# A change to a kernel

A Trainium2 kernel in raw Bass for eight cores. Each change is traced through the code before it is run; then its result is given, and at the end why.

## The inputs

From the reference program:

~~~python
kernel_name = 'mk_prb_d1_jaxref_2048_7d9f79'
def setup_inputs(seed: int = 0):
    np.random.seed(seed)
    _w = jnp.asarray
    def _L0_attn_setup():
        import jax, jax.numpy as jnp
        import numpy as np
        C = 8.0
        B, S, D = (4, 4096, 2048)
        key = jax.random.key(seed)
        k1, k2, k3, k4 = jax.random.split(key, 4)
        x = jax.random.normal(k1, (B, S, D), dtype=jnp.float32)
        std = 1.0 / np.sqrt(D)
        Wa = jax.random.normal(k2, (D, D), dtype=jnp.float32) * std
        Wx = jax.random.normal(k3, (D, D), dtype=jnp.float32) * std
        ba = jnp.zeros((D,), dtype=jnp.float32)
        bx = jnp.zeros((D,), dtype=jnp.float32)
        u = jax.random.uniform(k4, (D,), minval=0.9, maxval=0.999, dtype=jnp.float32)
        Lam = -jnp.log(u ** (-1.0 / C) - 1.0)
        return {'x': x, 'Wa': Wa, 'Wx': Wx, 'ba': ba, 'bx': bx, 'Lam': Lam}
    _L0_attn_in = _L0_attn_setup()
    def _L0_ffn_setup():
        import jax, jax.numpy as jnp
        import numpy as np
        RANK = 64
        SCALING = 1.0 / RANK
        TEMPERATURE = 1.0
        key = jax.random.key(seed)
        k_x, k_a, k_b, k_w = jax.random.split(key, 4)
        B_, S, D = (4, 2048, 2048)
        E, R, O = (8, RANK, 2048)
        x = jax.random.normal(k_x, (B_, S, D), dtype=jnp.float32)
        A = jax.random.normal(k_a, (E, R, D), dtype=jnp.float32) * (1.0 / np.sqrt(D))
        Bw = jax.random.normal(k_b, (E, O, R), dtype=jnp.float32) * 0.02
        Wr = jax.random.normal(k_w, (E, D), dtype=jnp.float32) * (1.0 / np.sqrt(D))
        br = jnp.zeros((E,), dtype=jnp.float32)
        return {'x': x, 'A': A, 'B': Bw, 'Wr': Wr, 'br': br}
    _L0_ffn_in = _L0_ffn_setup()
    _d = {
        "L0_attn_x": _L0_attn_in["x"],
        "L0_attn_Wa": _L0_attn_in["Wa"],
        "L0_attn_Wx": _L0_attn_in["Wx"],
        "L0_attn_ba": _L0_attn_in["ba"],
        "L0_attn_bx": _L0_attn_in["bx"],
        "L0_attn_Lam": _L0_attn_in["Lam"],
        "L0_ffn_A": _L0_ffn_in["A"],
        "L0_ffn_B": _L0_ffn_in["B"],
        "L0_ffn_Wr": _L0_ffn_in["Wr"],
        "L0_ffn_br": _L0_ffn_in["br"],
    }
    _x0 = _d["L0_attn_x"]
    _d["L0_attn_x"] = jax.random.normal(jax.random.fold_in(jax.random.key(seed), 1), (8, 2048, 2048), dtype=_x0.dtype)
    del _x0
    return _d
~~~

## The kernel

This version passes the check below. Parts that the changes do not touch are left out, as marked.

~~~python
import numpy as np
from contextlib import ExitStack
import concourse.bass as bass
import concourse.mybir as mybir
from concourse.bass_utils import run_bass_kernel_spmd
F32 = mybir.dt.float32
BF16 = mybir.dt.bfloat16
F16 = mybir.dt.float16
AF = mybir.ActivationFunctionType
ALU = mybir.AluOpType
AX = mybir.AxisListType.X
S = 2048
D = 2048
EPS = 1e-5
XS = 128.0
class Sem:
# ... lines 17 to 21 left out
    def up(self, *key, by=1):
        self.n += by
        self.at[key] = self.n
        return self.h
    def __getitem__(self, key):
        key = key if isinstance(key, tuple) else (key,)
# ... lines 28 to 32 left out
    def wait_ge(self, *marks):
        for sem, v in marks:
            if self.met.get(id(sem), 0) < v:
                self.met[id(sem)] = v
                self.e.wait_ge(sem.h, v)
# ... lines 38 to 42 left out
SOURCE = {"P1": "A11", "P2": "A12", "P6": "S2", "P5": "S1", "P7": "S3",
          "P3": "S4", "P4": "A22"}
XD, WB, YB0 = 16, 6, 7
# ... lines 46 to 70 left out
ITEMS = items()
NP = len(ITEMS)
AT = {it: q for q, it in enumerate(ITEMS)}
def roles():
    out = {}
    r = {"S1": 4, "A11": 5, "A21": 0, "S2": 1, "A12": 2, "A22": 3}
    for c in range(2):
        out[c, -2] = {"A11": WB, "A12": r["S1"], "A21": r["S2"], "A22": r["A12"]}
        out[c, -1] = {"A11": r["A11"], "A12": r["A21"], "A21": r["A22"], "A22": YB0}
        for u in EU:
            e = out[c, u]
            e["S1"], e["S2"] = e["A22"], e["A11"]
        r = {"A11": r["A11"], "A12": r["S2"], "A21": r["A22"], "A22": r["S1"],
             "S1": r["A21"], "S2": r["A12"]}
        for u in range(UNITS):
            out[c, u] = r
            if u < UNITS - 1:
                r = {"A11": r["S1"], "A12": r["A11"], "A21": r["A21"],
                     "A22": r["S2"], "S1": r["A12"], "S2": r["A22"]}
    for p in out.values():
# ... lines 91 to 96 stand in the diff
    before, after = {}, {}
    def put(where, q, *step):
        where.setdefault(q, []).append(step)
    for c in range(2):
        put(before, AT[c, -1, "P7"], "router", c, 0)
        put(before, AT[c, -1, "P3"], "gates", c, 0)
        put(before, AT[c, -2, "P4"], "router", c, 1)
# ... lines 104 to 120 left out
        for kt in range(8):
# ... lines 122 to 137 left out
def plan():
    steps = []
    add = steps.append
    before, after = extras()
    def item(q):
        add(("combine", q + LA + 1))
        steps.extend(before.get(q, ()))
        add(("product", q))
        add(("prep", q + LA))
# ... lines 147 to 155 stand in the diff
    for u in EU:
# ... lines 157 to 189 stand in the diff
        if kt == 3:
            add(("prep", 3))
            add(("post", 0))
        if kt == 5:
            add(("prep", 4))
            add(("post", 1))
    add(("product", 3))
# ... lines 197 to 224 stand in the diff
    nc = bass.Bass("TRN2", target_bir_lowering=False)
    def din(name, shape, dt=F32):
        return nc.dram_tensor(name, shape, dt, kind="ExternalInput").ap()
    xin = din("x", [S, D])
    xT = din("xT", [D, S])
# ... lines 230 to 243 left out
    def sem(name):
        return Sem(top.enter_context(nc.semaphore(name)), name, marks, known)
    def sb(name, shape, dt=F32):
        return top.enter_context(nc.sbuf_tensor(name, shape, dt))
    ident = sb("identf", [128, 128])
    ones = sb("onesf", [128, 128])
# ... lines 250 to 255 left out
    epsb = sb("epsb", [128, 2])
    wrhl = sb("wrhl", [128, 512], BF16)
    car = sb("car", [128, 16])
    st6 = sb("st6", [128, 24])
    mv = sb("mv", [128, 16])
    sd = sb("sd", [128, 8])
    rs = sb("rs", [128, 8])
# ... lines 263 to 274 left out
    xs = [sb(f"xs{j}", [128, 8192], F16) for j in range(7)]
# ... lines 276 to 281 left out
    bank = [top.enter_context(nc.psum_tensor(f"pb{j}", [128, 512], F32))
            for j in range(8)]
    cst_in = sem("cst_in")
    wr_in = sem("wr_in")
    id_in = sem("id_in")
# ... lines 287 to 292 stand in the diff
    slot_in = [[sem(f"slot_in{j}_{h}") for h in range(2)] for j in range(7)]
    bt_in = [sem(f"bt_in{j}") for j in range(2)]
    hg_in = [sem(f"hg_in{j}") for j in range(NR)]
    hg_out = [sem(f"hg_out{j}") for j in range(2)]
    y_out = [sem(f"y_out{j}") for j in range(4)]
    pe_stat, pe_made, pe_spread, pe_gate, pe_prod, pe_y = (
        sem(n) for n in ("pe_stat", "pe_made", "pe_spread", "pe_gate", "pe_prod", "pe_y"))
    act_x, act_g, act_w, act_r = (sem(n) for n in ("act_x", "act_g", "act_w", "act_r"))
    pool_x, pool_g, pool_w = (sem(n) for n in ("pool_x", "pool_g", "pool_w"))
    dve_s, dve_x, dve_g, dve_w, dve_r = (
        sem(n) for n in ("dve_s", "dve_x", "dve_g", "dve_w", "dve_r"))
    steps = plan()
    def ks(kt):
        return slice(kt * 128, kt * 128 + 128)
# ... lines 307 to 310 left out
    def xc(j, kt, lo=False):
# ... lines 312 to 315 left out
    def source(tb, n):
        return ch[n][:] if tb else x32(1 if n < 8 else 3, n % 8)
    wb = [w[:] for w in wf] + [aux[:], btb[:].bitcast(F32)]
    auxh = [half(aux, o) for o in range(2)]
    T = [half(pa, i) for i in range(5)]
    BMT = T[0]
    DIAG = [[pa[:, 512 + 512 * w + 128 * i:640 + 512 * w + 128 * i] for i in range(4)]
# ... lines 323 to 325 left out
        "p (s w n) -> p s w n", s=2, w=2) for i in range(2)]
    sign16 = T[4].bitcast(BF16)
# ... lines 328 to 333 stand in the diff
    AB, IB, SB = [ch[j] for j in (2, 3, 4, 5)], [ch[j] for j in (6, 6, 7, 8)], ch[9:13]
    HT = {(0, 0): T[0], (1, 0): T[1], (0, 1): T[2], (1, 1): T[3], (2, 1): ch[6][:],
          (3, 1): ch[7][:], (2, 0): ch[8][:], (3, 0): ch[9][:]}
    LG, GX = (ch[10], ch[11]), (ch[12], ch[13])
    SG = [ch[14][:].bitcast(BF16), ch[15][:].bitcast(BF16)]
    def rt(c, hp, blk):
        j = blk if c or hp == 7 else blk % 2
        return (ch[14][:], ch[15][:], T[3], T[4])[j], rt_in[j]
# ... lines 342 to 352 left out
    def tiles(first, step, n=2):
# ... lines 354 to 357 left out
    def split_source(m):
        first, slots = SPLITS[m]
# ... lines 360 to 366 left out
    def g4b(t):
        return bass.AP(t, 0, [[4, 128], [1, 4], [0, 8]])
    def g4s(t, o):
        return bass.AP(t, o, [[32, 128], [8, 4]])
# ... lines 371 to 373 left out
    def split_of(c, j, kt):
        if c:
# ... lines 376 to 383 stand in the diff
                6: (source(1, kt + 8), dve_x["norm", 1, kt + 8]),
                5: (source(1, kt), dve_x["first T1", kt]), 1: (source(1, kt), dve_x["first T2", kt])}[j]
# ... lines 386 to 394 left out
    def weight_source(c, u, name):
        src = SOURCE[name]
# ... lines 397 to 401 left out
    def sync_program(sync):
        q = Eng(sync)
        def load(c, u, name, key=None):
# ... lines 405 to 416 left out
        def prep(i):
# ... lines 418 to 456 left out
        def post(i):
# ... lines 458 to 486 left out
        for step in steps:
            k, a = step[0], step[1:]
            if k == "constants":
                sync.dma_start(ones[:], on_d).then_inc(cst_in.up("ones", by=16), 16)
            elif k == "x load":
# ... lines 492 to 497 stand in the diff
                s, m = a
                hh, kt, slots = s // 8, s % 8, SPLITS[m][1]
                q.wait_ge(act_x["pair", s, m], pool_x["pair", s, m])
                for n, j in enumerate(slots):
                    sync.dma_start(xd[j, :, kt, :, hh * 256:hh * 256 + 256],
                                   PAIR[m % 2][:, n]).then_inc(
                        pair_out[m % 2][n].up(s, m, by=16), 16)
            elif k == "reload":
# ... lines 506 to 508 left out
                if h == 1 and j in (0, 4, 5, 6):
                    q.wait_ge(dve_r["row", 0, j, 7])
                sync.dma_start(xs[j][:, h * 4096:h * 4096 + 4096],
                               xd[j, :, h * 4:h * 4 + 4].rearrange("p k w n -> p (k w n)")
                               ).then_inc(slot_in[j][h].up(j, by=16), 16)
# ... lines 514 to 522 left out
            elif k == "prep":
                prep(*a)
            elif k == "post":
                post(*a)
# ... lines 527 to 529 left out
    def tensor_program(tensor):
        q = Eng(tensor)
        def router(c, tb):
# ... lines 533 to 539 stand in the diff
                q.wait_ge(*split_of(c, j, kt % 8))
                for lo in (False, True):
                    g = n % 4
                    mm = tensor.matmul(bank[RB[tb]][32 * g:32 * g + 32, :],
                                       wrhl[:, kt * 32:kt * 32 + 32], xc(j, kt % 8, lo),
                                       start=(n < 4 and not lo), stop=(n >= len(parts) - 4 and lo),
                                       skip_group_check=True, tile_position=(0, 32 * g))
            mm.then_inc(pe_gate.up("router", c, tb), 1)
        def y(i):
# ... lines 549 to 552 left out
            for o in range(2):
# ... lines 554 to 556 left out
                for tb in range(2):
# ... lines 558 to 564 left out
                    for n, (w, m) in enumerate(((bh, mh), (bh, ml), (bl, mh))):
                        mm = tensor.matmul(bank[YB[blk]][:], w, m,
                                           start=(kb == 0 and n == 0), stop=(kb == 3 and n == 2),
                                           skip_group_check=True)
# ... lines 569 to 594 left out
        def product(i):
# ... lines 596 to 610 left out
            for kt in range(8):
                q.wait_ge(*split_of(c, j, kt))
                for n, (w, lo_x) in enumerate(((hi, False), (hi, True), (lo, False))):
                    mm = tensor.matmul(bank[b][:], w[:, ks(kt)], xc(j, kt, lo_x),
                                       start=(start and kt == 0 and n == 0),
                                       stop=(stop and kt == 7 and n == 2),
                                       skip_group_check=True)
            mm.then_inc(pe_prod.up(i), 1)
        made, earlier_made = 0, {}
# ... lines 620 to 637 stand in the diff
                if made < 3:
                    q.wait_ge(dve_x["norm", 1, 15], dve_x["signs"])
                else:
                    q.wait_ge(*earlier_made[made % 3])
                j, plus, minus = MADE[name]
                for src, sign in ((plus, 1), (minus, -1)):
                    q.wait_ge(*split_of(0, src, kt))
                    for lo in (False, True):
                        mm = tensor.matmul(bank[b][:], SIGN[sign], xc(src, kt, lo),
                                           start=(sign == 1 and not lo),
                                           stop=(sign == -1 and lo), skip_group_check=True)
                mm.then_inc(pe_made.up(name, kt), 1)
                earlier_made[made % 3] = split_of(0, j, kt)
                made += 1
            elif k == "spread":
                hh, w = a
                q.wait_ge(dve_x["diagonals", hh], cst_in["ones"])
                if w:
                    q.wait_ge(act_x["spread", hh])
                else:
                    q.wait_ge(dve_x["n", 7] if hh else dve_r["add", 0, -2, "P3"])
                for i in range(4):
                    mm = tensor.matmul(bank[SCB][:, ks(i)], ones[:], DIAG[w][i],
                                       start=True, stop=True, skip_group_check=True)
                mm.then_inc(pe_spread.up(hh, w), 1)
            elif k == "router":
                router(*a)
            elif k == "gates":
# ... lines 666 to 669 left out
                for j in range(4):
                    mm = tensor.matmul(bank[GB[tb]][:, j * 8:j * 8 + 8], LG[tb][:, ks(j)],
                                       selr[:], start=True, stop=True, skip_group_check=True)
                mm.then_inc(pe_gate.up("logits", c, tb), 1)
            elif k == "gated":
# ... lines 675 to 677 left out
                for j in range(4):
                    mm = tensor.matmul(bank[GB[n % 2]][:, ks(j)], GX[n % 2][:, ks(j)], ident[:],
                                       start=True, stop=True, skip_group_check=True)
                mm.then_inc(pe_gate.up("rows", c, n), 1)
            elif k == "product":
                product(*a)
    def scalar_program(scalar):
        q = Eng(scalar)
        def split(j, kt, src):
            scalar.activation(xc(j, kt), src, AF.Copy).then_inc(
                act_x.up("hi", j, kt), 1)
        def sig(c, u, blk, src, bias, ht):
            dst = (IB if u % 2 else AB)[blk]
            scalar.activation(dst[:], src, AF.Sigmoid, bias=bias[:, ht:ht + 1],
                              scale=1.0 / XS).then_inc(act_r.up("sig", c, u, blk), 1)
        def copy(i):
            c, u, name = ITEMS[i]
            q.wait_ge(pe_prod[i])
            if u < 0:
                e = u + 2
                dst = {"P1": T[e], "P6": T[2 + e], "P7": ch[6 + e][:], "P4": ch[8 + e][:]}[name]
                if c and name == "P6" and e:
                    q.wait_ge(dve_r["out", 0, 7, 2])
                elif c and name == "P7":
                    q.wait_ge(dve_r["scan", 0, 7, 1 + e])
# ... lines 703 to 709 stand in the diff
                dst = dst[:]
                if v >= 0:
# ... lines 712 to 714 left out
            scalar.activation(dst, bank[u % 2][:], AF.Copy).then_inc(
                act_r.up("copy", c, u, name), 1)
        def post(i):
# ... lines 718 to 723 left out
            bias = bx if isx else ba
            h1, h2 = hp, hp + 8
            if not isx and name == "P2":
                q.wait_ge(dve_r["add", c, u, "P2"], id_in["ident"])
# ... lines 728 to 737 left out
            if isx and name == "P6":
                for blk in range(4):
                    q.wait_ge(act_r["square", c, hp, blk])
                    scalar.activation(SB[blk][:], SB[blk][:], AF.Sqrt, scale=-1.0,
                                      bias=1.0).then_inc(act_r.up("root", c, hp, blk), 1)
# ... lines 743 to 767 left out
            if not isx and name == "P4":
                for blk, ht in ((0, h1), (3, h2), (1, h1), (2, h2)):
                    q.wait_ge(act_r["sig", c, u, blk], act_x["decay"])
                    scalar.activation(AB[blk][:], AB[blk][:], AF.Exp,
                                      scale=cng[:, ht:ht + 1]).then_inc(
# ... lines 773 to 782 left out
        for step in steps:
            k, a = step[0], step[1:]
            if k == "constants":
                scalar.dma_start(T[4][:, 0:128], wr_d).then_inc(wr_in.up("wr", by=16), 16)
                for t, d, name in ((lam, lam_d, 0), (selr, sel_d, 0), (brb, brb_d, 0),
                                   (ba, ba_d, 0), (bx, bx_d, 0), (ident, id_d, "ident")):
                    scalar.dma_start(t[:], d).then_inc(id_in.up(name, by=16), 16)
                q.wait_ge(id_in["ident"])
                scalar.activation(cng[:], lam[:], AF.Exp, scale=-1.0).then_inc(act_x.up("e"), 1)
                q.wait_ge(act_x["e"])
                scalar.activation(lam[:], cng[:], AF.Ln, bias=1.0).then_inc(act_x.up("ln"), 1)
                q.wait_ge(act_x["ln"])
                scalar.activation(cng[:], lam[:], AF.Copy, scale=-8.0).then_inc(
# ... lines 796 to 819 stand in the diff
                j, kt = a
                src, mark = split_tile(j, kt)
                q.wait_ge(mark)
                if j == 1:
                    q.wait_ge(*split_of(0, 0, kt))
                split(j, kt, src)
            elif k == "made":
# ... lines 827 to 829 left out
                if name == "X3":
                    q.wait_ge(*split_of(0, 4, kt))
# ... lines 832 to 838 stand in the diff
                                      AF.Sqrt, bias=epsb[:, 0:1]).then_inc(act_x.up("sd", hh), 1)
            elif k == "spread":
                hh, w = a
                if w == 0:
# ... lines 843 to 845 left out
                    scalar.activation(BMT, bank[SCB][:], AF.Copy).then_inc(
                        act_x.up("spread", hh), 1)
# ... lines 848 to 854 stand in the diff
                    q.wait_ge(pe_made["X3", 7])
                row = 1024 + n // 4 * 128
                scalar.dma_start(T[n % 5], xin[row:row + 128, n % 4 * 512:n % 4 * 512 + 512]
                               ).then_inc(st_in[n % 5].up("later", n, by=16), 16)
            elif k == "land":
# ... lines 860 to 866 left out
                for tb in range(2):
                    col = 1024 + tb * 512 + hh * 256
                    src = xT[:, col:col + 256].rearrange("(h k p) n -> k p h n", h=2, k=8)
                    scalar.dma_start(tiles(2 * tb, 1), src[kt]).then_inc(
# ... lines 871 to 879 left out
            elif k == "router":
                c, tb = a
                q.wait_ge(pe_gate["router", c, tb])
# ... lines 883 to 889 stand in the diff
                q.wait_ge(dve_g["ls", *a])
                scalar.activation(g_ex[:], g_ls[:], AF.Exp).then_inc(act_g.up("exp", *a), 1)
            elif k == "gated":
# ... lines 893 to 896 left out
                if n >= 2:
                    q.wait_ge(hg_out[n % 2][c, n - 2])
# ... lines 899 to 905 stand in the diff
                o = hgd[c, kb].rearrange("p (w t n) -> p w t n", w=2, t=2)[:, :, tb, :]
                scalar.dma_start(o, sg.rearrange("p (w n) -> p w n", w=2)).then_inc(
                    hg_out[n % 2].up(c, n, by=16), 16)
            elif k == "prep":
                i = a[0]
                if i >= NP:
# ... lines 912 to 915 left out
                if name[0] == "H":
                    kb = int(name[1])
                    q.wait_ge(*[hg_out[m % 2][c, m] for m in range(8) if GATED[m][1] == kb])
# ... lines 919 to 924 stand in the diff
            elif k == "post":
                post(*a)
    def vector_program(vector):
        q = Eng(vector)
        def add(i):
            c, u, name = ITEMS[i]
            if u < 0:
                e = u + 2
                t = {"P2": T[e], "P7": ch[6 + e][:], "P3": T[2 + e]}[name]
                q.wait_ge(pe_prod[AT[c, u, "P5"] if name == "P7" else i],
                          act_r["copy", c, u, {"P2": "P1", "P7": "P7", "P3": "P6"}[name]])
                vector.tensor_tensor(t, t, bank[2 + e][:], ALU.add).then_inc(
                    dve_r.up("add", c, u, name), 1)
                return
            isx = u % 2
            s, b, blk = {"P2": (S1B, C_, 0), "P7": (S1B, C_, 3), "P3": (S2B, C_, 1)}[name]
            dst = (IB if isx else AB)[blk]
            hp = u // 2
            q.wait_ge(pe_prod[AT[c, u, "P5"] if name == "P7" else i],
                      act_r["copy", c, u, {"P2": "P1", "P7": "P7", "P3": "P6"}[name]])
            if isx and hp == 0:
                q.wait_ge(*gating_done(c))
            if isx and name == "P3":
                q.wait_ge(dve_r["scan", c, hp, 0])
            elif hp > 0 or c:
                q.wait_ge(dve_r["scan", *before(c, hp), 1 if isx and name == "P2" else blk])
            vector.tensor_tensor(dst[:], s[:], bank[b][:], ALU.add).then_inc(
                dve_r.up("add", c, u, name), 1)
# ... lines 953 to 975 left out
        def scan(c, hp, blk):
            row, tb = blk // 2, blk % 2
# ... lines 978 to 1008 left out
        def post(i):
# ... lines 1010 to 1047 left out
            vector.tensor_tensor(wb[r["S1"]], wb[r["A21"]], wb[r["A22"]], ALU.add).then_inc(
                dve_w.up("S1", c, u), 1)
# ... lines 1050 to 1052 left out
            vector.tensor_tensor(wb[r["S3"]], wb[r["A11"]], wb[r["A21"]], ALU.subtract).then_inc(
                dve_w.up("S3", c, u), 1)
        def combine(i):
# ... lines 1056 to 1060 left out
            if name == "P6":
# ... lines 1062 to 1076 left out
                q.wait_ge(dve_w["S1", c, u], wb_in[r["A11"]]["A11", c, u])
# ... lines 1078 to 1085 left out
        def build(s, kk):
            if kk == 0:
                hh = s // 8
                q.wait_ge(land_in[0]["land", s], land_in[1]["land", s], act_x["spread", hh])
# ... lines 1090 to 1092 left out
                vector.tensor_tensor(all_tiles, all_tiles, all_scales, ALU.mult).then_inc(
                    dve_x.up("n", s), 1)
            elif kk == 2:
                q.wait_ge(dve_x["n", s], act_x["pair", s, 0], pool_x["pair", s, 0])
                vector.tensor_tensor(tiles(0, 2), tiles(2, 1), tiles(0, 2), ALU.subtract
                                     ).then_inc(dve_x.up("T1 T3", s), 1)
                q.wait_ge(dve_x["T1 T3", s], act_x["pair", s, 1], pool_x["pair", s, 1])
                vector.tensor_tensor(LT[3], LT[3], LT[0], ALU.subtract).then_inc(
                    dve_x.up("T2", s), 1)
# ... lines 1102 to 1115 stand in the diff
            if k == "constants":
                vector.memset(epsb[:, 0:1], EPS).then_inc(dve_x.up("eps0"), 1)
                vector.memset(epsb[:, 1:2], EPS / XS ** 2).then_inc(dve_x.up("eps"), 1)
                vector.memset(wrhl[:], 0.0).then_inc(dve_x.up("router zero"), 1)
                q.wait_ge(id_in["ident"])
                vector.tensor_copy(SIGN[1], ident[:]).then_inc(dve_x.up("sign"), 1)
                vector.tensor_scalar(SIGN[-1], ident[:], -1.0, None, ALU.mult).then_inc(
                    dve_x.up("signs"), 1)
                q.wait_ge(wr_in["wr"], act_x["router"])
                vector.tensor_tensor(wr_view(8), wr_src, wr_view(0), ALU.subtract).then_inc(
# ... lines 1126 to 1144 stand in the diff
            elif k == "split" and a[0] == 6 and a[1] % 2:
                kt = a[1]
                q.wait_ge(act_x["hi", 6, kt])
                vector.tensor_tensor(xc(6, kt, True), source(1, kt + 8), xc(6, kt), ALU.subtract
                                     ).then_inc(dve_x.up("lo", 6, kt), 1)
            elif k == "T1":
                kt = a[0]
                q.wait_ge(dve_x["norm", 1, kt], dve_x["norm", 0, kt])
                vector.tensor_tensor(source(1, kt), source(1, kt), source(0, kt), ALU.subtract
                                     ).then_inc(dve_x.up("first T1", kt), 1)
            elif k == "T2":
                kt = a[0]
                q.wait_ge(dve_x["norm", 1, kt + 8], *split_of(0, 5, kt))
                vector.tensor_tensor(source(1, kt), source(1, kt + 8), source(1, kt), ALU.subtract
                                     ).then_inc(dve_x.up("first T2", kt), 1)
            elif k == "made":
                name, kt = a
                j = MADE[name][0]
                q.wait_ge(pe_made[name, kt], act_x["hi", j, kt])
                if name == "X3":
                    q.wait_ge(*split_of(0, 4, kt))
                vector.tensor_tensor(xc(j, kt, True), bank[TMPB[made % 3]][:], xc(j, kt),
                                     ALU.subtract).then_inc(dve_x.up("lo", j, kt), 1)
                made += 1
# ... lines 1169 to 1175 stand in the diff
                    q.wait_ge(*[done["pair", 7, m] for m in (2, 3) for done in (act_x, pool_x)])
                else:
                    q.wait_ge(act_x["sd", 1])
                    vector.reciprocal(rs[:], sd[:]).then_inc(dve_x.up("rs"), 1)
                for i in range(4):
                    o = 4 * hh + 8 * (i // 2) + 2 * (i % 2)
                    vector.tensor_scalar(DIAG[0][i], ident[:], mv[:, o:o + 1], float(D),
                                         ALU.mult, ALU.mult).then_inc(
                        dve_x.up("mean diagonal", hh, i), 1)
                q.wait_ge(dve_x["rs"])
                for i in range(4):
                    vector.tensor_scalar(DIAG[1][i], ident[:], rs[:, 4 * hh + i:4 * hh + i + 1],
                                         XS * D, ALU.mult, ALU.mult).then_inc(
# ... lines 1189 to 1193 left out
            elif k == "rows":
                c, n = a
                tb, kb = GATED[n]
                gv = bass.AP(g_g[tb], 2 * kb, [[32, 128], [8, 4], [1, 2], [0, 64]])
                q.wait_ge(dve_g["gates", c, tb])
                if n > 1:
                    q.wait_ge(pe_gate["rows", c, n - 2])
# ... lines 1201 to 1207 stand in the diff
                c, n = a
                tb, kb = GATED[n]
                u, name = ((-2, "P2"), (-1, "P2"), (-2, "P3"), (-1, "P3"), (-2, "P4"), (-1, "P4"),
                           (-2, "P7"), (-1, "P7"))[n]
                q.wait_ge(act_r["copy", c, u, "P4"] if name == "P4" else dve_r["add", c, u, name])
# ... lines 1213 to 1220 stand in the diff
            elif k == "post":
                post(*a)
    def gates(vector, q, c, tb):
        gb = GB[tb]
        q.wait_ge(pe_gate["logits", c, tb], id_in["ident"])
        vector.scalar_tensor_tensor(g_lt[:], bank[gb][:, 0:32], 1.0 / XS, brb[:], ALU.mult,
# ... lines 1227 to 1235 left out
        vector.reciprocal(g_rc[:], g_sm[:]).then_inc(dve_g.up("rc", c, tb), 1)
        q.wait_ge(dve_g["rc", c, tb])
        vector.tensor_tensor(g4(g_pr), g4(g_ex), g4b(g_rc), ALU.mult).then_inc(
# ... lines 1239 to 1254 left out
        vector.tensor_tensor(g_c1[:], g_c1[:], g_c2[:], ALU.mult).then_inc(
            dve_g.up("c", c, tb), 1)
        q.wait_ge(dve_g["c", c, tb])
        vector.scalar_tensor_tensor(g_g[tb][:], g_pr[:], 1.0 / (64.0 * XS), g_c1[:], ALU.mult,
                                    ALU.mult).then_inc(dve_g.up("gates", c, tb), 1)
    def pool_program(pool):
        q = Eng(pool)
        def less(dst, src, hi, mark, *key_of):
# ... lines 1263 to 1274 stand in the diff
                    continue
                q.wait_ge(act_x["hi", j, kt])
                if j == 1:
                    q.wait_ge(*split_of(0, 0, kt))
                less(xc(j, kt, True), split_tile(j, kt)[0], xc(j, kt), pool_x, "lo", j, kt)
            elif k == "build":
                s, kk = a
                for m in {1: (0, 1), 3: (2, 3)}.get(kk, ()):
                    q.wait_ge(act_x["pair", s, m])
# ... lines 1284 to 1312 left out
    with nc.Block("all") as blk:
        @blk.sync
        def _(sync):
            sync_program(sync)
        @blk.tensor
        def _(tensor):
            tensor_program(tensor)
        @blk.scalar
        def _(scalar):
            scalar_program(scalar)
        @blk.vector
        def _(vector):
            vector_program(vector)
        @blk.gpsimd
        def _(gpsimd):
# ... lines 1328 to 1379 left out
~~~

## The check

Each version is built for the chip and then run in the instruction-level simulator with its race detector on. The run must end, and the outputs must be finite and agree with the reference within bounds. A version can fail by a data race, a semaphore race, a deadlock, NaN or inf, wrong values, a read of memory that it has not written, or a refusal by the build. The simulator fills memory that was never written with NaN and refuses most reads of bytes that still belong to an earlier tile. The race detector takes semaphore waits and drains, with what follows from them, as order. Queue order serves between TensorE's matmuls and transposes, except in the row-tile case below; on another engine it does not order a compute instruction's write after an earlier compute instruction's read, whatever the distance. It also counts as data races, when nothing orders them, two engines on one PSUM bank and 32-partition quadrant, reads included; two matmuls from different row tiles of one tiling mode into one bank and quadrant; and two Pool instructions in which different Q7 cores both read or both write the same 16 partitions, the cores being counted from each operand's start partition. A wait on an engine's compute instruction covers its earlier compute instructions. Most reads of SBUF or PSUM bytes last written under another tensor's name are refused, padding included.

## Change 1, to the kernel above

~~~diff
--- before.py
+++ after.py
@@ -91,6 +91,7 @@
         p["S3"], p["S4"] = p["A21"], p["A12"]
     return out
 ROLE = roles()
+EARLY = (0, 1, 2, 3, 8, 9, 10, 11)
 GATED = [(0, 0), (0, 1), (1, 0), (1, 1), (0, 2), (0, 3), (1, 2), (1, 3)]
 SPLITS = ((0, (0, 4)), (3, (6,)), (0, (5, 3)), (2, (2, 1)))
 def extras():
@@ -147,9 +148,13 @@
         steps.extend(after.get(q, ()))
         add(("post", q))
     add(("constants",))
-    for tb in range(2):
-        for n in range(XD):
-            add(("x load", tb, n))
+    for n in range(XD):
+        add(("x load", 0, n))
+    for i in range(4):
+        for h in range(2):
+            add(("row load", i, h))
+    for n in range(XD):
+        add(("x load", 1, n))
     for name in ("A11", "A12"):
         for u in EU:
             add(("load", 0, u, name))
@@ -157,33 +162,32 @@
         for name in ("A21", "A22"):
             add(("load", 0, u, name))
     for n in range(XD):
-        add(("mean", 0, n))
+        add(("mean", n))
     add(("mean out", 0))
     for n in range(XD):
         add(("centre", 0, n))
-    add(("scale", 0))
-    for n in range(XD):
-        add(("mean", 1, n))
+        add(("first stats", n))
+    add(("first means",))
+    for n in EARLY:
+        add(("centre", 1, n))
+    add(("scale",))
+    add(("first scales",))
     for kt in range(8):
         add(("norm", 0, kt))
         add(("split", 0, kt))
-        if kt == 3:
-            add(("mean out", 1))
-    add(("prep", 0))
-    for n in range(XD):
-        add(("centre", 1, n))
-    add(("product", 0))
-    add(("prep", 1))
-    add(("product", 1))
+    for q in range(2):
+        add(("prep", q))
+        add(("product", q))
     for kt in range(8):
         add(("norm", 0, kt + 8))
         add(("split", 4, kt))
     for u in EU:
-        add(("first sums", u))
-    add(("scale", 1))
+        add(("first S1", u))
     add(("prep", 2))
     add(("product", 2))
     for kt in range(8):
+        if kt not in EARLY:
+            add(("centre", 1, kt))
         add(("norm", 1, kt))
         add(("T1", kt))
         add(("split", 5, kt))
@@ -197,28 +201,36 @@
     add(("post", 2))
     add(("product", 4))
     for kt in range(8):
+        if kt + 8 not in EARLY:
+            add(("centre", 1, kt + 8))
         add(("norm", 1, kt + 8))
         add(("T2", kt))
         add(("split", 1, kt))
         if kt == 2:
             add(("prep", 5))
             add(("post", 3))
-        if kt == 4:
-            add(("combine", 6))
-            add(("prep", 6))
     add(("product", 5))
     add(("post", 4))
-    add(("combine", 7))
+    add(("first S3", -2))
+    add(("combine", 6))
+    add(("prep", 6))
     for kt in range(8):
         add(("made", "T3", kt))
+        if kt == 3:
+            add(("first S3", -1))
+            add(("combine", 7))
+            add(("prep", 7))
+    add(("product", 6))
+    add(("post", 5))
+    for kt in range(8):
         add(("made", "X3", kt))
         add(("split", 6, kt))
         if kt == 1:
-            add(("prep", 7))
-        if kt == 4:
             add(("prep", 8))
-    add(("post", 5))
-    for q in range(6, NP):
+    add(("combine", 10))
+    add(("prep", 9))
+    add(("post", 6))
+    for q in range(7, NP):
         item(q)
     return steps
 def program(marks, known):
@@ -287,6 +299,7 @@
     wb_in = [sem(f"wb_in{j}") for j in range(8)]
     x_in = [[sem(f"x_in{tb}_{n}") for n in range(16)] for tb in range(2)]
     rt_in = [sem(f"rt_in{j}") for j in range(4)]
+    row_in = [sem(f"row_in{i}_{h}") for i in range(4) for h in range(2)]
     st_in = [sem(f"st_in{j}") for j in range(5)]
     land_in = [sem(f"land_in{j}") for j in range(2)]
     pair_out = [[sem(f"pair_out{j}_{n}") for n in range(2)] for j in range(2)]
@@ -328,6 +341,9 @@
     SIGN = {1: sign16[:, 256:384], -1: sign16[:, 384:512]}
     MB, VB, TMPB = (4, 6), (5, 7), (4, 6, 5)
     MEAN = [half(ring[3][:].bitcast(F32), tb) for tb in range(2)]
+    ROWS = [xs[j][:].bitcast(F32)[:, 2048 * i:2048 * i + 2048] for j in (2, 6) for i in range(2)]
+    FIRST = [[xs[5][:].bitcast(F32)[:, 512 * w + 128 * i:512 * w + 128 * i + 128]
+              for i in range(4)] for w in range(2)]
     RB, GB = (4, 5), (6, 7)
     C_, SCB, YB = 3, 2, (4, 5, 6, 7)
     S1B, S2B, XSB = ch[0], ch[1], ch[13]
@@ -376,8 +392,12 @@
             return (slot_in[j][kt // 4][j],)
         by_dve = j in (2, 3) or (j == 6 and kt % 2)
         return act_x["hi", j, kt], (dve_x if by_dve else pool_x)["lo", j, kt]
+    def by_pool(tb, n):
+        return n in EARLY[4:] if tb else n % 3 == 2
     def centred(tb, n):
-        return (pool_x if n % 3 == 2 else dve_x)["centred", tb, n]
+        return (pool_x if by_pool(tb, n) else dve_x)["centred", tb, n]
+    def first_built():
+        return split_of(0, 3, 7) + split_of(0, 6, 6) + split_of(0, 6, 7)
     def split_tile(j, kt):
         return {0: (source(0, kt), dve_x["norm", 0, kt]),
                 4: (source(0, kt + 8), dve_x["norm", 0, kt + 8]),
@@ -492,6 +512,11 @@
                 tb, n = a
                 sync.dma_start(source(tb, n), xT[ks(n), tcols(0, tb)]).then_inc(
                     x_in[tb][n].up("x", by=16), 16)
+            elif k == "row load":
+                i, h = a
+                sync.dma_start(ROWS[i][:, 1024 * h:1024 * h + 1024],
+                               xin[512 + 128 * i:640 + 128 * i, 1024 * h:1024 * h + 1024]
+                               ).then_inc(row_in[2 * i + h].up("row", by=16), 16)
             elif k == "load":
                 load(*a)
             elif k == "keep":
@@ -533,7 +558,7 @@
             if c:
                 q.wait_ge(dve_r["y", 0, 7, tb])
             else:
-                q.wait_ge(*split_of(0, 3, 7), act_x["router"], dve_x["router"])
+                q.wait_ge(*first_built(), act_x["router"], dve_x["router"])
             parts = [(0 if kt < 8 else 4, kt) for kt in range(16)] if tb == 0 else \
                 [(j, kt) for kt in range(16) for j in ((5, 0) if kt < 8 else (6,))]
             for n, (j, kt) in enumerate(parts):
@@ -620,18 +645,25 @@
         for step in steps:
             k, a = step[0], step[1:]
             if k == "mean":
-                tb, n = a
-                q.wait_ge(cst_in["ones"], x_in[tb][n]["x"])
-                mm = tensor.matmul(bank[MB[tb]][:], ones[:], source(tb, n), start=(n == 0),
+                n = a[0]
+                q.wait_ge(cst_in["ones"], x_in[0][n]["x"])
+                mm = tensor.matmul(bank[MB[0]][:], ones[:], source(0, n), start=(n == 0),
                                    stop=(n == XD - 1), skip_group_check=True)
                 if n == XD - 1:
-                    mm.then_inc(pe_stat.up("mean", tb), 1)
-            elif k == "centre":
-                tb, n = a
-                q.wait_ge(act_x["square", tb, n])
-                tensor.matmul(bank[VB[tb]][:], ones[:], T[n % 4], start=(n == 0),
+                    mm.then_inc(pe_stat.up("mean", 0), 1)
+            elif k == "centre" and a[0] == 0:
+                n = a[1]
+                q.wait_ge(act_x["square", n])
+                tensor.matmul(bank[VB[0]][:], ones[:], T[n % 4], start=(n == 0),
                               stop=(n == XD - 1), skip_group_check=True).then_inc(
-                    pe_stat.up("square", tb, n), 1)
+                    pe_stat.up("square", n), 1)
+            elif k in ("first means", "first scales"):
+                w = int(k == "first scales")
+                q.wait_ge(dve_x["first diagonals", w])
+                for i in range(4):
+                    mm = tensor.matmul(bank[(MB[1], VB[1])[w]][:, ks(i)], ones[:], FIRST[w][i],
+                                       start=True, stop=True, skip_group_check=True)
+                mm.then_inc(pe_stat.up("first spread", w), 1)
             elif k == "made":
                 name, kt = a
                 b = TMPB[made % 3]
@@ -703,7 +735,7 @@
                 elif c and name == "P4":
                     q.wait_ge(y_out[0][0, 7] if e else dve_r["scan", 0, 7, 3])
                 elif name == "P4":
-                    q.wait_ge(*split_of(0, 3, 7))
+                    q.wait_ge(*first_built())
             else:
                 dst, v, last = {"P1": (S1B, u - 1, "P7"), "P6": (S2B, u - 1, "P3"),
                                 "P7": (S1B, u, "P2")}[name]
@@ -796,24 +828,25 @@
                     act_x.up("decay"), 1)
                 q.wait_ge(wr_in["wr"], dve_x["router zero"])
                 scalar.activation(wr_view(0), wr_src, AF.Copy).then_inc(act_x.up("router"), 1)
-            elif k == "centre":
-                tb, n = a
-                q.wait_ge(centred(tb, n))
+            elif k == "centre" and a[0] == 0:
+                n = a[1]
+                q.wait_ge(centred(0, n))
                 if n >= 4:
-                    q.wait_ge(pe_stat["square", tb, n - 4])
-                elif tb:
-                    q.wait_ge(pe_stat["square", 0, 12 + n])
-                scalar.activation(T[n % 4], source(tb, n), AF.Square).then_inc(
-                    act_x.up("square", tb, n), 1)
+                    q.wait_ge(pe_stat["square", n - 4])
+                scalar.activation(T[n % 4], source(0, n), AF.Square).then_inc(
+                    act_x.up("square", n), 1)
             elif k == "scale":
-                tb = a[0]
-                q.wait_ge(pe_stat["square", tb, XD - 1], dve_x["eps"])
-                scalar.activation(bank[VB[tb]][:], bank[VB[tb]][:], AF.Sqrt,
+                q.wait_ge(pe_stat["square", XD - 1], dve_x["eps"])
+                scalar.activation(bank[VB[0]][:], bank[VB[0]][:], AF.Sqrt,
                                   bias=epsb[:, 1:2], scale=1.0 / XS ** 2).then_inc(
-                    act_x.up("root", tb), 1)
-            elif k == "mean out":
-                tb = a[0]
-                q.wait_ge(pe_stat["mean", tb])
+                    act_x.up("root"), 1)
+            elif k == "first scales":
+                q.wait_ge(dve_s["first aggr", 3])
+                scalar.activation(sd[:, 0:4], bass.AP(mv, 1, [[16, 128], [2, 4]]), AF.Sqrt,
+                                  bias=epsb[:, 0:1]).then_inc(act_x.up("first sd"), 1)
+            elif k in ("mean out", "first means"):
+                tb = int(k == "first means")
+                q.wait_ge(pe_stat["first spread", 0] if tb else pe_stat["mean", 0])
                 scalar.activation(MEAN[tb], bank[MB[tb]][:], AF.Copy).then_inc(
                     act_x.up("mean", tb), 1)
             elif k == "split":
@@ -832,7 +865,7 @@
                 split(j, kt, bank[TMPB[made % 3]][:])
                 made += 1
             elif k == "roots":
-                q.wait_ge(dve_s["aggr", 7])
+                q.wait_ge(dve_s["later aggr", 7])
                 for hh in range(2):
                     var = bass.AP(mv, 4 * hh + 1, [[16, 128], [8, 2], [2, 2]])
                     scalar.activation(bass.AP(sd, 4 * hh, [[8, 128], [2, 2], [1, 2]]), var,
@@ -848,7 +881,7 @@
             elif k == "later load":
                 n = a[0]
                 if n >= 5:
-                    q.wait_ge(dve_s["later", n - 5])
+                    q.wait_ge(dve_s["later", (n - 5) // 4, (n - 5) % 4])
                 elif n < 4:
                     q.wait_ge(act_g["hi", 0, n], pool_g["lo", 0, n])
                 else:
@@ -883,7 +916,7 @@
                 if c:
                     q.wait_ge(y_out[1 + tb][0, 7])
                 else:
-                    q.wait_ge(*split_of(0, 3, 7))
+                    q.wait_ge(*first_built())
                 scalar.activation(LG[tb][:], bank[RB[tb]][:], AF.Copy).then_inc(
                     act_g.up("logits", c, tb), 1)
             elif k == "gates":
@@ -899,7 +932,7 @@
                 elif c:
                     q.wait_ge(dve_r["out", 0, 7, n])
                 else:
-                    q.wait_ge(*split_of(0, 3, 7))
+                    q.wait_ge(*first_built())
                 scalar.activation(half(sg, 0), HT[kb, tb], AF.Copy).then_inc(
                     act_g.up("hi", c, n), 1)
                 q.wait_ge(act_g["hi", c, n], pool_g["lo", c, n])
@@ -919,6 +952,8 @@
                     scalar.dma_start(ring[i % NR][:], hgd[c, kb]).then_inc(
                         hg_in[i % NR].up(i, by=16), 16)
                     continue
+                if i == 3:
+                    q.wait_ge(centred(1, EARLY[-1]))
                 q.wait_ge(*weight_source(c, u, name))
                 scalar.activation(hilo(i)[0], wb[ROLE[c, u][SOURCE[name]]], AF.Copy).then_inc(
                     act_w.up("hi", i), 1)
@@ -1102,14 +1137,15 @@
                 q.wait_ge(dve_x["T2", s])
                 vector.tensor_tensor(LT[1], LT[1], LT[3], ALU.subtract).then_inc(
                     dve_x.up("X3", s), 1)
-        def stats(tile, piece, src, *key):
-            if piece == 0 and tile:
-                q.wait_ge(dve_s["aggr", tile - 1])
-            vector.bn_stats(st6[:, 6 * piece:6 * piece + 6], src).then_inc(dve_s.up(*key), 1)
+        def stats(tile, piece, src, when, earlier):
+            if piece == 0 and earlier:
+                q.wait_ge(dve_s[earlier])
+            vector.bn_stats(st6[:, 6 * piece:6 * piece + 6], src).then_inc(
+                dve_s.up(when, tile, piece), 1)
             if piece == 3:
-                q.wait_ge(dve_s[key])
+                q.wait_ge(dve_s[when, tile, piece])
                 vector.bn_aggr(mv[:, 2 * tile:2 * tile + 2], st6[:]).then_inc(
-                    dve_s.up("aggr", tile), 1)
+                    dve_s.up(when + " aggr", tile), 1)
         made = 0
         for step in steps:
             k, a = step[0], step[1:]
@@ -1126,19 +1162,40 @@
                     dve_x.up("router"), 1)
             elif k == "centre":
                 tb, n = a
-                if n % 3 != 2:
-                    q.wait_ge(act_x["mean", tb])
+                if not by_pool(tb, n):
                     v = source(tb, n)
+                    q.wait_ge(act_x["mean", tb], x_in[tb][n]["x"])
                     vector.tensor_tensor(v, v, bank[MB[tb]][:], ALU.subtract).then_inc(
                         dve_x.up("centred", tb, n), 1)
             elif k == "scale":
-                tb = a[0]
-                q.wait_ge(act_x["root", tb])
-                vector.reciprocal(bank[VB[tb]][:], bank[VB[tb]][:]).then_inc(
-                    dve_x.up("scale", tb), 1)
+                q.wait_ge(act_x["root"])
+                vector.reciprocal(bank[VB[0]][:], bank[VB[0]][:]).then_inc(dve_x.up("scale"), 1)
+            elif k == "first stats":
+                n = a[0]
+                i, piece = n // 4, n % 4
+                q.wait_ge(row_in[2 * i + piece // 2]["row"])
+                stats(i, piece, ROWS[i][:, 512 * piece:512 * piece + 512], "first",
+                      ("first aggr", i - 1) if i else None)
+            elif k == "first means":
+                q.wait_ge(dve_s["first aggr", 3], id_in["ident"])
+                for i in range(4):
+                    vector.tensor_scalar(FIRST[0][i], ident[:], mv[:, 2 * i:2 * i + 1], float(D),
+                                         ALU.mult, ALU.mult).then_inc(
+                        dve_x.up("first diagonals", 0), 1)
+            elif k == "first scales":
+                q.wait_ge(act_x["first sd"])
+                vector.reciprocal(rs[:, 0:4], sd[:, 0:4]).then_inc(dve_x.up("first rs"), 1)
+                q.wait_ge(dve_x["first rs"])
+                for i in range(4):
+                    vector.tensor_scalar(FIRST[1][i], ident[:], rs[:, i:i + 1], XS * D,
+                                         ALU.mult, ALU.mult).then_inc(
+                        dve_x.up("first diagonals", 1), 1)
             elif k == "norm":
                 tb, n = a
-                q.wait_ge(dve_x["scale", tb], act_x["square", tb, n])
+                if tb:
+                    q.wait_ge(pe_stat["first spread", 1], centred(1, n))
+                else:
+                    q.wait_ge(dve_x["scale"], act_x["square", n])
                 v = source(tb, n)
                 vector.tensor_tensor(v, v, bank[VB[tb]][:], ALU.mult).then_inc(
                     dve_x.up("norm", tb, n), 1)
@@ -1169,7 +1226,8 @@
             elif k == "later sum":
                 n = a[0]
                 q.wait_ge(st_in[n % 5]["later", n])
-                stats(n // 4, n % 4, T[n % 5], "later", n)
+                stats(n // 4, n % 4, T[n % 5], "later",
+                      ("later aggr", n // 4 - 1) if n > 3 else ("first aggr", 3))
             elif k == "diagonals":
                 hh = a[0]
                 if hh:
@@ -1201,7 +1259,7 @@
                 elif c:
                     q.wait_ge(dve_r["sx", 0, 7, 3], y_out[3][0, 7])
                 else:
-                    q.wait_ge(*split_of(0, 3, 7))
+                    q.wait_ge(*first_built())
                 vector.tensor_copy(GX[n % 2].rearrange("p (j e r) -> p j e r", j=4, e=2), gv
                                    ).then_inc(dve_g.up("rows", c, n), 1)
             elif k == "gated":
@@ -1213,8 +1271,9 @@
                 q.wait_ge(pe_gate["rows", c, n])
                 vector.tensor_tensor(HT[kb, tb], HT[kb, tb], bank[GB[n % 2]][:], ALU.mult
                                      ).then_inc(dve_g.up("gated", c, n), 1)
-            elif k == "first sums":
+            elif k == "first S1":
                 sum1(0, *a)
+            elif k == "first S3":
                 sum3(0, *a)
             elif k == "combine":
                 combine(*a)
@@ -1263,12 +1322,15 @@
             pool.tensor_tensor(dst, src, hi, ALU.subtract).then_inc(mark.up(*key_of), 1)
         for step in steps:
             k, a = step[0], step[1:]
-            if k == "mean out":
-                tb = a[0]
+            if k in ("mean out", "first means"):
+                tb = int(k == "first means")
                 q.wait_ge(act_x["mean", tb])
-                for n in range(2, XD, 3):
-                    v = source(tb, n)
-                    less(v, v, MEAN[tb], pool_x, "centred", tb, n)
+                for n in range(XD):
+                    if by_pool(tb, n):
+                        v = source(tb, n)
+                        if tb:
+                            q.wait_ge(x_in[1][n]["x"])
+                        less(v, v, MEAN[tb], pool_x, "centred", tb, n)
             elif k == "split":
                 j, kt = a
                 if j == 6 and kt % 2:
~~~

### Trace

1. The diff, in order.
 - `EARLY`: n = 0-3 and 8-11.
 - `plan`: "row load" between the two x loads; "mean" and squares only for tb 0; new "first stats", "first means", "first scales"; "centre 1" split into early and late; "first sums" split into "first S1" and "first S3"; T3 made before X3, with product 6 between; item 6 written out.
 - `row_in`: 8 semaphores.
 - `ROWS`: four 2048-wide F32 views over xs[2], xs[6]. `FIRST`: eight 128-wide F32 blocks in xs[5].
 - `by_pool`, `centred`, `first_built`; the latter replaces `split_of(0,3,7)` in router, P4 copy, gated and rows.
 - Sync: row DMA. TensorE: `mean` without tb, spread into banks 6 and 7. ScalarE: no tb 1 squares, new `first sd`, MEAN[1] from bank 6, extra wait in prep 3. VectorE: `stats` with new keys, `FIRST` diagonals, new waits. Pool: centring by `by_pool`.

2. Shapes of the row views. xs[j] has 8192 F16, so 4096 F32: i = 0, 1 fill xs[2], i = 2, 3 fill xs[6]. The load (i,h) fills 1024 columns and increments `row_in[2 * i + h]`. First trip n=0: i=0, piece 0, waits row_in[0]. n=6: i=1, piece 2, waits row_in[3], columns 1024-1535. n=15: i=3, piece 3, row_in[7]. Every read has its own full-16 semaphore.

3. Does anything else hold xs[2], xs[6] or xs[5] then? tb 0 lies in xs[1], xs[3]; tb 1 in ch[0..15]; split 0 and 4 write xs[0] and xs[4]. Slot 6 is rewritten by ScalarE after `dve_x["norm", 1, kt + 8]`, which follows all `first stats` on VectorE; a wait covers the earlier instructions. T3 and X3 are made only after TensorE waits `dve_x["norm", 1, 15]`; ScalarE and VectorE wait on `pe_made`. Whichever slot T3 takes, the row reads are over. xs[5] is rewritten after `dve_x["first T1", kt]`, which follows norm 1, which waits `pe_stat["first spread", 1]`; all reads of FIRST precede that.

4. Statistics. `st6` piece 0 of tile i waits `("first aggr", i - 1)`; the aggregate waits on piece 3, which covers 0-2. Tile 3 writes mv[:,6:8]. The mean scalars at 0,2,4,6 wait `first aggr 3`; ScalarE's `bass.AP(mv, 1, [[16,128],[2,4]])` reads columns 1,3,5,7 after the same mark. epsb column 0 was written earlier on VectorE, so that wait covers it too.

5. Do later aggregates overwrite mv while `first means` still reads it on VectorE itself? Queue order does not serve. VectorE later waits `pe_stat["first spread", 1]`, and TensorE had waited `first diagonals` 0 and 1; that orders the reads of mv and rs. ScalarE's read is ordered by `act_x["first sd"]`. sd is rewritten after `later aggr 7`, which follows the reciprocal. The WAR set is closed.

6. Values. The diagonals are mean·D and rs·XS·D; `ones` turned sums into means for tb 0, so it carries 1/D, and the later DIAG path uses the same factors. tb 0 gives 1/sqrt(v/XS² + EPS/XS²) = XS/sd; tb 1 gives XS·rs with `bias=epsb[:, 0:1]` = EPS. They agree. Rows 512+128i fit token half 1, provided `tcols(0,1)`, whose body is left out, means 512-1023.

7. PSUM. Bank 6: TensorE writes four 128-column blocks, ScalarE copies it after `first spread 0`, VectorE reads after `act_x["mean", 1]`, so the two readers are ordered. Late centring n=4-7 and 12-15 still reads bank 6, n=15 being last; the next TensorE write there is a `made`, after norm 1,15. Bank 7 is written by `first scales` and read only by norm 1. Each block uses start=True; the Trainium skill's PSUM page says that first_mm clears bits over the bank, not data, so the four non-accumulating blocks survive.

8. MEAN[1] and ring[3]. ScalarE no longer waits on each tb 1 centring through its squares. Could prep 3 overwrite MEAN while Pool reads it? `if i == 3: q.wait_ge(centred(1, EARLY[-1]))` waits Pool's n=11, the last of 8-11. Pool waits for each x load, no later step, so this cannot cycle. VectorE reads bank 6 rather than MEAN.

9. Removed waits. Norm 1 lost the square mark and gained `centred(1, n)`: n=0 its own, n=8 Pool's, n=12 its own late one. tb 1 squares no longer touch T; the last tb 0 square is matched by `pe_stat["square", 15]` in `scale`, so copies into T[0..3] are safe.

10. Early order. VectorE: tb 0 centring and stats, diagonals 0, early centring, scale, diagonals 1. ScalarE: squares, mean 1, root, first sd. TensorE: square sums, spread 0, spread 1. Each wait points backwards in the shared step order, and the row and x loads wait on nothing. No cycle forms.

11. Product 6 before X3: could it need X3 or slot 6? S3 now precedes combine 6, and the EU roles put S2 in A11's slot, so the items read as P6 at 6 and 7, using T2 in slot 1, whose splits are already stepped. `item(q)` had combine q+4 and prep q+3; combine 10, prep 9, post 6 reproduce item 6, and item 7 starts at combine 11. Extras keyed at 6 would be lost; the printed keys name P7, P3 and P4, and the remaining ones are left out.

12. Does S2 overwrite A11 while S3 reads it, now that `first S3 -2` stands directly before combine 6 on VectorE? The printed wait names `dve_w["S1", c, u]` and A11's load; the lines before and after it, inside the P6 branch, are left out. A mark on S3 cannot be seen or denied. Previously there was much work between them, so this neighbourhood is newly tight. The new order itself keeps S3 before A11 is lost.

13. Late readers of ch. P4 copies write ch[8], ch[9], which Pool and VectorE read for slot 6. With X3 and split 6 moved behind product 6, `first_built` adds lo 6,6 (Pool, last even) and lo 6,7 (VectorE, last odd), covering all earlier ones. P7 copies into ch[6], ch[7] follow a product that TensorE runs after it waited slot 1's splits, so T2's readers are done.

14. Forecast: no printed line yields a fault. The riskiest new access is prep 3's write over MEAN, closed by `q.wait_ge(centred(1, EARLY[-1]))`; the remaining doubt is the unseen wait between S3 and S2. A pass is expected.

Verdict before the run: it passes the check (chance of passing: 71 in 100).

### Result

The version passed the check. It also gave the right result on a Trainium2 chip.

## Why change 1 passed

A near version failed with a data race:

~~~text
PsumBankConflict: PSUM bank conflict (core 0): DVE READ(pb6) and the earlier Activation READ(pb6) both use PSUM bank 6, partitions 0-31, and nothing orders them: the earlier instruction is Activation instruction #29 and engine DVE is only synchronized with Activation instructions through #28.
Prior Instruction I-9198 : ACT Activation out=[dt.float32@ring3_set+512:[[1024, 128], [1, 512]]] in=[dt.float32@pb6_set:[[512, 128], [1, 512]], 0, 1, 0] func=ActivationFunctionType.Copy  update:S[act_x]++1
[cut]
~~~

From that version to this one (the hunks that bear on the fault; 6 others are left out):

~~~diff
--- before.py
+++ after.py
@@ -1163,8 +1165,5 @@
                 if not by_pool(tb, n):
                     v = source(tb, n)
-                    if tb:
-                        q.wait_ge(pe_stat["first spread", 0], x_in[1][n]["x"])
-                    else:
-                        q.wait_ge(act_x["mean", 0])
+                    q.wait_ge(act_x["mean", tb], x_in[tb][n]["x"])
                     vector.tensor_tensor(v, v, bank[MB[tb]][:], ALU.subtract).then_inc(
                         dve_x.up("centred", tb, n), 1)
~~~

The place that broke in the near version is bank 6, filled in `first means`. TensorE fills it, then two engines read it: ScalarE's `scalar.activation(MEAN[tb], bank[MB[tb]][:], AF.Copy)` and VectorE's centring, which subtracts `bank[MB[tb]][:]` for n = 0-3 early and 4-7, 12-15 late. Pool does n = 8-11 from the SBUF copy.

The line that holds is `q.wait_ge(act_x["mean", tb], x_in[tb][n]["x"])`. The copy waits `pe_stat["first spread", 0]`, so one wait orders VectorE after both the matmuls and the ScalarE read.

The near version waited `pe_stat["first spread", 0]` directly for tb 1. That released both readers from the same matmul with no order between them. Its message names the pair: the Activation copy from `pb6` into `ring3`, and `DVE READ(pb6)`, with DVE synchronized only through Activation #28 while the copy is #29.

The deciding rule, that two engines' reads of one bank and quadrant conflict, comes from the message and the check. The Trainium skill's PSUM page agrees: ScalarE-read with VectorE-read raised `PSUM_COLLISION` in measurement. The near version on a chip: not run.

The `first_built` edits came in the same diff; no message shows what the narrower `split_of(0, 3, 7)` wait would do.

The trace in hindsight. Step 7 decided it: it orders the ScalarE copy and the VectorE reads of bank 6 by `act_x["mean", 1]`, the line the near version lacked. Step 14 ranked the `MEAN` overwrite as riskiest instead; the near run points at the bank.

Step 7, "read only by norm 1", holds for the values that `first scales` spreads, not for bank 7 over the whole kernel: `GB = (6, 7)` and `YB = (4, 5, 6, 7)` use it too, and `gates` with tb 1 and `gated` with odd n read it on VectorE.

Step 2, "Every read has its own full-16 semaphore", is true of the eight row loads but not of the 16 `bn_stats` reads: two pieces wait on each of the eight. The order is sound all the same, since each semaphore serves one load.

Left-out lines carried step 6 (`tcols`), step 8 (`NR`), step 11 (item order, extras), step 12 (the waits around S2 and S3) and the P7 part of step 13. The pass settles those doubts for the check's run, without showing which line does it.

To carry over. When a change lets a second engine read a PSUM bank that another engine copies out, check that one reader waits for the other reader's mark, not only for the matmul that filled the bank.
